# A change to a kernel

A Trainium2 kernel in Tile for eight cores. Each change is traced through the code before it is run; then its result is given, and at the end why.

## The inputs

From the reference program:

~~~python
kernel_name = 'mk_xattn_ffn_d1_seqx_r8_7290b5'
~~~

The reference program's inputs, by name, type and shape, before any split over the cores:

~~~text
x: bfloat16 [64, 64, 128]
ctx_1024: bfloat16 [64, 64, 128]
L0_xattn_ln_g: bfloat16 [128]
L0_xattn_ln_b: bfloat16 [128]
L0_xattn_cln_g: bfloat16 [128]
L0_xattn_cln_b: bfloat16 [128]
L0_xattn_Wq: bfloat16 [128, 1024]
L0_xattn_Wkv: bfloat16 [128, 128]
L0_xattn_Wo: bfloat16 [1024, 128]
L0_xattn_Wff1: bfloat16 [128, 1024]
L0_xattn_Wff2: bfloat16 [512, 128]
L0_ffn_ln1_g: bfloat16 [128]
L0_ffn_ln1_b: bfloat16 [128]
L0_ffn_ln2_g: bfloat16 [128]
L0_ffn_ln2_b: bfloat16 [128]
L0_ffn_wq: bfloat16 [128, 128]
L0_ffn_bq: bfloat16 [128]
L0_ffn_wk: bfloat16 [128, 128]
L0_ffn_bk: bfloat16 [128]
L0_ffn_wv: bfloat16 [128, 128]
L0_ffn_bv: bfloat16 [128]
L0_ffn_wo: bfloat16 [128, 128]
L0_ffn_bo: bfloat16 [128]
L0_ffn_gate_w: bfloat16 [128, 8]
L0_ffn_gate_b: bfloat16 [8]
L0_ffn_w1: bfloat16 [8, 128, 512]
L0_ffn_b1: bfloat16 [8, 512]
L0_ffn_w2: bfloat16 [8, 512, 128]
L0_ffn_b2: bfloat16 [8, 128]
~~~

## The kernel

This version passes the check below. Parts that the changes do not touch are left out, as marked.

~~~python
import numpy as np
from concourse import bass, mybir
F32 = mybir.dt.float32
BF16 = mybir.dt.bfloat16
ACTF = mybir.ActivationFunctionType
ALU = mybir.AluOpType
AX = mybir.AxisListType
EPS = 1e-5
ET = mybir.EngineType
MAN = {ET.PE, ET.Activation, ET.DVE, ET.Pool}
ENGS = (ET.PE, ET.Activation, ET.DVE, ET.Pool, ET.SP)
SH = ("core_a", "core_b", "hbm")
def _rearr(a, pat, sizes):
    def parse(t):
        groups, cur = [], None
        for tok in t.replace("(", " ( ").replace(")", " ) ").split():
            if tok == "(":
                cur = []
            elif tok == ")":
                groups.append(cur)
                cur = None
            elif cur is None:
# ... lines 23 to 48 left out
    def __init__(self, make, shape, dtype, tag=None):
        self.make, self.real, self.shape, self.dtype, self.tag = make, None, shape, dtype, tag
        self.free = int(np.prod(shape[1:]))
        self.writer = np.full((4, self.free), -1, dtype=np.int32)
        self.readers = []
        self.users = set()
        if tag is None:
            self.real = make()
    def tile(self):
        if self.real is None:
            self.real = self.make()
        return self.real
    def __getitem__(self, key):
        idx = np.arange(self.free).reshape([1] + list(self.shape[1:]))
        return View(self, (), idx, 0, self.shape[0])[key]
class View:
    def __init__(self, buf, ops, idx, p0, p1):
        self.buf, self.ops, self.idx, self.p0, self.p1 = buf, ops, idx, p0, p1
    def __getitem__(self, key):
        k = key if isinstance(key, tuple) else (key,)
        f, p0, p1 = k[0], self.p0, self.p1
        if f.start is not None or f.stop is not None:
            p0, p1 = self.p0 + (f.start or 0), (self.p0 + f.stop if f.stop is not None else p1)
        return View(self.buf, self.ops + (("__getitem__", (key,), {}),), self.idx[(slice(None),) + k[1:]], p0, p1)
    def rearrange(self, pat, **kw):
        return View(self.buf, self.ops + (("rearrange", (pat,), kw),), _rearr(self.idx, pat, kw), self.p0, self.p1)
    def unsqueeze(self, d):
        return View(self.buf, self.ops + (("unsqueeze", (d,), {}),), np.expand_dims(self.idx, d), self.p0, self.p1)
    def broadcast_to(self, shape):
        return View(self.buf, self.ops + (("broadcast_to", (shape,), {}),),
                    np.broadcast_to(self.idx, [1] + list(shape[1:])), self.p0, self.p1)
    def ap(self):
        a = self.buf.tile()
        for name, args, kw in self.ops:
            a = getattr(a, name)(*args, **kw)
        return a
    def mask(self):
        m = np.zeros((4, self.buf.free), dtype=bool)
        m[self.p0 // 32:(self.p1 + 31) // 32, self.idx.reshape(-1)] = True
        return m
    def n(self):
        return int(np.prod(self.idx.shape))
def raw(x):
    return x.ap() if isinstance(x, View) else x
class Op:
    __slots__ = ("eng", "fn", "dur", "deps", "done", "mode", "bufs", "bias", "t0", "cols", "conc", "grp", "n")
class Recorder:
    LAT, SAME, phase = {"PE": 0.2, "ACT": 0.19, "DVE": 0.17, "Pool": 0.1}, {"PE": 0.0, "ACT": 0.1, "DVE": 0.12, "Pool": 0.1}, 8.6
    def __init__(self, slots):
        self.log, self.slots, self.ops, self.direct, self.bias, self.ndma, self.tdma = [], slots, [], True, 0.0, 0, 0.0
        self.issued, self.t0, self.cyc, self.grp = 0, 0.0, 0.0007, 0
# ... lines 100 to 103 left out
        op.deps, op.bufs = set(), set()
# ... lines 105 to 127 left out
    def dma(self, eng, out, in_):
        nbytes = out.n() * (out.p1 - out.p0) * 2
        self.ndma += 1
        self.tdma = max(self.tdma, 1.9 + 0.36 * self.ndma) + nbytes / 345e3 + 0.02
        op = Op()
        op.eng, op.fn, op.dur, op.done, op.mode, op.bias = "DMA", None, 0.0, self.tdma, None, 0.0
        self.note(op, [], [out])
        eng.dma_start(out=out.ap(), in_=in_)
    def call(self, eng, dur, reads, fn):
        op = Op()
        op.eng, op.fn, op.dur, op.done, op.mode, op.bias = eng, fn, dur, None, None, self.bias
        self.note(op, reads, [])
    def add(self, eng, real, meth, args, kw):
        def fn():
            getattr(real, meth)(*[raw(a) for a in args], **{k: raw(v) for k, v in kw.items()})
# ... lines 143 to 146 left out
        op.eng, op.fn, op.done, op.mode, op.bias = eng, fn, None, None, self.bias
# ... lines 148 to 179 left out
    def flush(self, t0=0.0, trials=250, limit=1.3):
        ops, first = self.ops, self.issued
        macro, of = [], {}
# ... lines 183 to 244 left out
        for _, a, fin in order:
# ... lines 246 to 248 left out
        for _, a, _ in sorted(order):
# ... lines 250 to 253 left out
    def place(self, info, prio):
        n, eng, dur, preds, succ, ready0, psum, uses, pe, modes, t0 = info
        lat, same = self.LAT, self.SAME
# ... lines 257 to 265 left out
        mode, order, cols, end = "f", [], {}, t0
        streak = {}
        TICK = 3.413
        while len(order) < n:
# ... lines 270 to 294 left out
            if e == "PE":
                if modes[a] != mode:
                    st += 0.1
                    mode = modes[a]
                k = int((st + self.phase) / TICK)
                if k not in streak:
                    streak[k] = streak.get(k - 1, 0) + 1 if cols.get(k - 1, 0.0) >= 3250 else 0
                r = 1 / 1200.0 if streak[k] == 0 else (1 / 2400.0 if streak[k] == 1 else 1 / 1950.0)
                d = 0.0
                for nn, cc, cw in pe[a]:
                    d += max(0.026, nn * r / cc)
                    kk = int((st + d + self.phase) / TICK)
                    cols[kk] = cols.get(kk, 0.0) + cw
            fin = st + d
            free[e] = fin
            if fin > end:
                end = fin
            order.append((st, a, fin))
            for b in psum[a]:
                if b not in held:
# ... lines 315 to 321 left out
            for x in succ[a]:
                v = fin + (same if eng[x] == e else lat)[e]
                if v > rt[x]:
                    rt[x] = v
# ... lines 326 to 330 left out
    def __init__(self, rec, name, real):
        self._rec, self._name, self._real = rec, name, real
    def __getattr__(self, meth):
        return lambda *a, **k: self._rec.add(self._name, self._real, meth, a, k)
def input_shard_spec():
    return {"x": (SH, None, None), "ctx_1024": (SH, None, None)}
def kernel(tc, ins, outs):
    nc = tc.nc
    rec = Recorder({"mm": 8})
    V, S, G, T = Eng(rec, "DVE", nc.vector), Eng(rec, "ACT", nc.scalar), Eng(rec, "Pool", nc.gpsimd), Eng(rec, "PE", nc.tensor)
    out = outs[0]
    I = lambda n: ins["L0_" + n]
    with (
        tc.sbuf_pool(name="work", bufs=1) as sb,
        tc.sbuf_pool(name="rot", bufs=2) as rot,
        tc.psum_pool(name="ps", bufs=1) as pp,
    ):
        class cp:
            @staticmethod
            def tile(shape, dtype, name):
                return Buf(lambda: sb.tile(shape, dtype, name=name), shape, dtype)
        class rp:
            count = 0
            @staticmethod
            def tile(shape, dtype, name, tag=None, bufs=2):
                if rec.direct:
                    return Buf(lambda: rot.tile(shape, dtype, name=name, tag=tag or name, bufs=bufs), shape, dtype)
                rp.count += 1
                return cp.tile(shape, dtype, f"{name}_{rp.count}")
        wp = cp
        def ps(name, shape=(128, 512), dtype=F32, tag="mm", bufs=2):
            tag = "mm"
            return Buf(lambda: pp.tile(list(shape), dtype, name=name, tag=tag, bufs=rec.slots[tag]), shape, dtype, tag)
        ident = cp.tile([128, 128], BF16, name="ident")
        G.memset(ident[:], 1.0)
        G.affine_select(out=ident[:], in_=ident[:], pattern=[[-1, 128]], compare_op=ALU.is_equal,
                        fill=0.0, base=0, channel_multiplier=1)
        shift = cp.tile([128, 1], F32, name="shift")
        G.memset(shift[:], -32.0)
        onesc = cp.tile([128, 1], BF16, name="onesc")
        G.memset(onesc[:], 1.0)
        mhalf = cp.tile([128, 8], F32, name="mhalf")
        G.memset(mhalf[:], -0.5)
        xs = cp.tile([128, 4, 128], BF16, name="xs")
        cs = cp.tile([128, 4, 128], BF16, name="cs")
# ... lines 376 to 379 left out
        VA = ["xattn_ln_g", "xattn_ln_b", "xattn_cln_g", "xattn_cln_b"]
        VB = ["ffn_ln1_g", "ffn_ln1_b", "ffn_ln2_g", "ffn_ln2_b", "ffn_bq", "ffn_bk", "ffn_bv"]
        vra = cp.tile([4, 128], BF16, name="vra")
        for i, n in enumerate(VA):
            rec.dma(nc.sync if i < 2 else nc.scalar, vra[i:i + 1, :], I(n).rearrange("(o d) -> o d", o=1))
        rec.dma(nc.sync, xs[:, 2:4], xv[:, 2:4])
        rec.dma(nc.scalar, cs[:, 2:4], cv[:, 2:4])
        wkv = cp.tile([128, 128], BF16, name="wkv")
        rec.dma(nc.sync, wkv[:], I("xattn_Wkv")[:, :])
        wq1 = cp.tile([128, 1024], BF16, name="wq1")
        rec.dma(nc.sync, wq1[:], I("xattn_Wq")[:, :])
        wf1 = cp.tile([128, 1024], BF16, name="wf1")
        rec.dma(nc.sync, wf1[:], I("xattn_Wff1")[:, :])
        wo1 = cp.tile([128, 8, 128], BF16, name="wo1")
        rec.dma(nc.sync, wo1[:], I("xattn_Wo").rearrange("(c p) n -> p c n", p=128))
        wf2r = cp.tile([128, 4, 128], BF16, name="wf2r")
        rec.dma(nc.sync, wf2r[:], I("xattn_Wff2").rearrange("(p c) n -> p c n", c=4))
        wq2 = cp.tile([128, 128], BF16, name="wq2")
        wk2 = cp.tile([128, 128], BF16, name="wk2")
        wv2 = cp.tile([128, 128], BF16, name="wv2")
        wo2 = cp.tile([128, 128], BF16, name="wo2")
# ... lines 401 to 404 left out
        vrb = cp.tile([7, 128], BF16, name="vrb")
        for i, n in enumerate(VB):
            rec.dma(nc.sync, vrb[i:i + 1, :], I(n).rearrange("(o d) -> o d", o=1))
        bo_r = cp.tile([1, 128], BF16, name="bo_r")
        rec.dma(nc.sync, bo_r[:], I("ffn_bo").rearrange("(o d) -> o d", o=1))
        b1p = cp.tile([128, 512], BF16, name="b1p")
        b2p = cp.tile([128, 128], BF16, name="b2p")
        ohp = cp.tile([128, 512], BF16, name="ohp")
        for t in (b1p, b2p, ohp):
            G.memset(t[:], 0.0)
        rec.dma(nc.sync, b1p[0:8, :], I("ffn_b1")[:, :])
        rec.dma(nc.sync, b2p[0:8, :], I("ffn_b2")[:, :])
        gb_r = cp.tile([1, 8], BF16, name="gb_r")
        rec.dma(nc.sync, gb_r[:], I("ffn_gate_b").rearrange("(o d) -> o d", o=1))
        gw = cp.tile([128, 8], BF16, name="gw")
        rec.dma(nc.sync, gw[:], I("ffn_gate_w")[:, :])
        w1 = cp.tile([128, 8, 512], BF16, name="w1")
        w2 = cp.tile([128, 8, 4, 128], BF16, name="w2")
        rec.dma(nc.sync, w1[:], I("ffn_w1").rearrange("e d f -> d e f"))
        rec.dma(nc.sync, w2[:], I("ffn_w2").rearrange("e (p c) h -> p e c h", c=4))
        ones1 = cp.tile([1, 128], BF16, name="ones1")
        V.memset(ones1[:], 1.0)
        v1bd = cp.tile([128, 4, 2, 65], BF16, name="v1bd")
# ... lines 428 to 430 left out
        def vec_cols(rows, names, dst):
            vps = ps("vps", (128, 8), BF16)
            n = len(names)
            T.transpose(vps[:, 0:n], rows[:], ident[0:n, 0:n])
            V.tensor_copy(out=dst[:], in_=vps[:, 0:n])
            return {nm: dst[:, i:i + 1] for i, nm in enumerate(names)}
        def ln_stats(src, hf, name):
            st = rp.tile([128, 2, 6], F32, name="st_" + name, tag="lnst" + str(hf))
            mv = rp.tile([128, 2, 2], F32, name="mv_" + name, tag="lnmv" + str(hf))
            for k in range(2):
                V.bn_stats(out=st[:, k, :], in_=src[:, hf * 2 + k, :])
            for k in range(2):
                V.bn_aggr(out=mv[:, k, :], in_=st[:, k, :])
            return mv
        def rpow(items, hf, name):
            n = len(items)
            w = rp.tile([128, 2 * n], F32, name="w_" + name, tag=f"lnw{name}{hf}")
            r = rp.tile([128, 2 * n], F32, name="r_" + name, tag=f"lnr{name}{hf}")
            for i, (mv, a, b) in enumerate(items):
                V.tensor_scalar(out=w[:, 2 * i:2 * i + 2], in0=mv[:, :, 1], scalar1=a, scalar2=b, op0=ALU.mult, op1=ALU.add)
            G.tensor_tensor(out=r[:], in0=w[:], in1=mhalf[:, 0:2 * n], op=ALU.pow)
            return [r[:, 2 * i:2 * i + 2] for i in range(n)]
        def normalize(dst, src, hf, mv, r):
            for k in range(2):
                V.tensor_scalar(out=dst[:, hf * 2 + k, :], in0=src[:, hf * 2 + k, :], scalar1=mv[:, k, 0:1], scalar2=r[:, k:k + 1],
                                op0=ALU.subtract, op1=ALU.mult)
        def transpose2(src, hf, name):
            tp = ps("tp_" + name, (128, 2, 128), BF16)
            for k in range(2):
                T.transpose(tp[:, k, :], src[:, hf * 2 + k, :], ident[:])
            return tp[:].rearrange("p k t -> p (k t)")
        def hs(hf):
            return slice(hf * 256, hf * 256 + 256)
        zx = wp.tile([128, 4, 128], BF16, name="zx")
        zc = wp.tile([128, 4, 128], BF16, name="zc")
        xnT = wp.tile([128, 512], BF16, name="xnT")
        cnT = wp.tile([128, 512], BF16, name="cnT")
        vca = cp.tile([128, 4], F32, name="vca")
        wkk = cp.tile([128, 2, 64], BF16, name="wkk")
        col = {}
        def s_ln0(hf):
# ... lines 472 to 479 left out
            tpx = transpose2(zx, hf, "x")
            V.tensor_scalar(out=xnT[:, hs(hf)], in0=tpx, scalar1=col["xattn_ln_g"],
                            scalar2=col["xattn_ln_b"], op0=ALU.mult, op1=ALU.add)
            tpc = transpose2(zc, hf, "c")
            S.activation(out=cnT[:, hs(hf)], in_=tpc, func=ACTF.Identity,
                         scale=col["xattn_cln_g"], bias=col["xattn_cln_b"])
            if hf == 0:
                V.tensor_copy(out=wkk[:], in_=wkv[:, 0:64].unsqueeze(1).broadcast_to([128, 2, 64]))
            yield
        KT = wp.tile([128, 512], BF16, name="KT")
        QT = wp.tile([128, 8, 512], BF16, name="QT")
        def s_qkv1(hf):
            kps = ps("kps", (128, 256))
            T.matmul(kps[:], lhsT=wkk[:].rearrange("p a d -> p (a d)"), rhs=cnT[:, hs(hf)], start=True, stop=True)
            S.activation(out=KT[:, hs(hf)], in_=kps[:], func=ACTF.Copy, scale=0.125)
            vp = ps("vp1", (128, 2, 64))
            for k in range(2):
                t0 = hf * 256 + k * 128
                T.matmul(vp[:, k, :], lhsT=cnT[:, t0:t0 + 128], rhs=wkv[:, 64:128], start=True, stop=True)
            for b2 in range(2):
                sl = slice(b2 * 64, b2 * 64 + 64)
                V.tensor_copy(out=v1bd[sl, hf * 2:hf * 2 + 2, b2, 0:64], in_=vp[sl, :, :])
            yield 0.8
            for j in range(4):
                q = ps("qps", (128, 2, 256), tag="mm" if j % 2 else "st")
                for a in range(2):
                    hp = j * 2 + a
                    T.matmul(q[:, a, :], lhsT=wq1[:, hp * 128:(hp + 1) * 128], rhs=xnT[:, hs(hf)], start=True, stop=True)
                (V.tensor_copy if j == 3 else S.copy)(out=QT[:, j * 2:j * 2 + 2, hs(hf)], in_=q[:])
                yield 0.6
        OT = wp.tile([128, 4, 8, 128], BF16, name="OT")
        PT = wp.tile([128, 4, 2, 512], BF16, name="PT")
        def s_st1(p):
            for hh in range(2):
                h0 = hh * 64
                st = ps("st", tag="st", bufs=2)
                for b2 in range(2):
                    t0 = p * 128 + b2 * 64
                    T.matmul(st[b2 * 64:b2 * 64 + 64, :], lhsT=KT[h0:h0 + 64, t0:t0 + 64],
                             rhs=QT[h0:h0 + 64, :, t0:t0 + 64], start=True, stop=True)
                S.activation(out=PT[:, p, hh, :], in_=st[:], func=ACTF.Exp)
                yield 1.0
        def s_st1_safe(p):
            for hh in range(2):
                h0 = hh * 64
                st = ps("st", (128, 8, 64), tag="st", bufs=2)
                for b2 in range(2):
                    t0 = p * 128 + b2 * 64
                    for hp in range(8):
                        T.matmul(st[b2 * 64:b2 * 64 + 64, hp, :], lhsT=QT[h0:h0 + 64, hp, t0:t0 + 64],
                                 rhs=KT[h0:h0 + 64, t0:t0 + 64], start=True, stop=True)
                mx = rp.tile([128, 8], F32, name="mx")
                V.tensor_reduce(out=mx[:], in_=st[:], axis=AX.X, op=ALU.max)
                sm = rp.tile([128, 8, 64], F32, name="sm")
                V.tensor_tensor(out=sm[:], in0=st[:], in1=mx[:].unsqueeze(2).broadcast_to([128, 8, 64]), op=ALU.subtract)
                pe = rp.tile([128, 8, 64], BF16, name="pe")
                S.activation(out=pe[:], in_=sm[:], func=ACTF.Exp)
                for b2 in range(2):
                    sl = slice(b2 * 64, b2 * 64 + 64)
                    pt = ps("pt", (128, 8, 64), tag="st", bufs=2)
                    for hp in range(8):
                        T.matmul(pt[sl, hp, :], lhsT=pe[sl, hp, :], rhs=ident[sl, sl], start=True, stop=True)
                    V.tensor_copy(out=PT[sl, p, hh, :], in_=pt[sl].rearrange("p h i -> p (h i)"))
            yield 1.0
        rc1 = [wp.tile([128, 2, 2, 2, 4], F32, name=f"rc1_{h}") for h in range(2)]
        rc2 = [wp.tile([128, 2, 16], F32, name=f"rc2_{h}") for h in range(2)]
        def s_av1(p, q):
            On = rp.tile([128, 2, 2, 2, 64], BF16, name="On", bufs=4)
            Ons[p, q] = On
            rec = rc1[p // 2][:, p % 2, q]
            for h4 in range(2):
                ov = ps("ov", (128, 2, 2, 65))
                for hh in range(2):
                    c0 = (q * 2 + h4) * 128
                    T.matmul(ov[:, :, hh, :], lhsT=PT[:, p, hh, c0:c0 + 128], rhs=v1bd[:, p, :, :], start=True, stop=True)
                ovv = ov[:, :, :, :].rearrange("p b h c -> p (b h) c")
                V.reciprocal(out=rec[:, h4], in_=ovv[:, :, 64])
                V.tensor_tensor(out=On[:, h4].rearrange("p b h d -> p (b h) d"), in0=ovv[:, :, 0:64],
                                in1=rec[:, h4].unsqueeze(2).broadcast_to([128, 4, 64]), op=ALU.mult)
            yield 0.9
        Ons = {}
        def s_tr1(p, q):
            On = Ons[p, q]
            tp = ps("tpo", (128, 2, 2, 2, 64), BF16)
            for j in range(4):
                T.transpose(tp[:, j // 2, :, j % 2, :], On[:, j // 2, j % 2].rearrange("p h d -> p (h d)"), ident[:])
            S.copy(out=OT[:, p, 4 * q:4 * q + 4].rearrange("p h t -> p (h t)"), in_=tp[:].rearrange("p a c b i -> p (a c b i)"))
            yield 0.5
        def s_attn1(p):
            yield from s_av1(p, 0)
            yield from s_av1(p, 1)
            yield from s_tr1(p, 0)
            yield from s_tr1(p, 1)
        uT = wp.tile([128, 4, 512], BF16, name="uT")
        wf1v = wf1[:].rearrange("p (a f c) -> p a c f", a=2, c=4)
        def s_ffn(hf, j):
            gp, hps = ps("gp", (128, 2, 256))[:, :], ps("hps", (128, 2, 256))[:, :]
            for a in range(2):
                T.matmul(gp[:, a, :], lhsT=wf1v[:, 1, 2 * j + a], rhs=xnT[:, hs(hf)], start=True, stop=True)
            for a in range(2):
                T.matmul(hps[:, a, :], lhsT=wf1v[:, 0, 2 * j + a], rhs=xnT[:, hs(hf)], start=True, stop=True)
            th = rp.tile([128, 2, 256], BF16, name="th")
            S.activation(out=th[:], in_=gp, func=ACTF.Tanh, scale=0.5)
            u1 = rp.tile([128, 2, 256], BF16, name="u1")
            V.scalar_tensor_tensor(out=u1[:], in0=th[:], scalar=1.0, in1=gp, op0=ALU.add, op1=ALU.mult)
            V.tensor_tensor(out=uT[:, 2 * j:2 * j + 2, hs(hf)], in0=u1[:], in1=hps, op=ALU.mult)
            yield 1.2
        x1 = wp.tile([128, 4, 128], F32, name="x1")
        def s_out1(hf):
            h2 = slice(hf * 2, hf * 2 + 2)
            xo = ps("xo", (128, 2, 128))
            for k in range(2):
                p = hf * 2 + k
                for c in range(4):
                    T.matmul(xo[:, k, :], lhsT=uT[:, c, p * 128:(p + 1) * 128], rhs=wf2[:, c, :], start=(c == 0), stop=False)
                for hp in range(8):
                    T.matmul(xo[:, k, :], lhsT=OT[:, p, hp, :], rhs=wo1[:, hp, :], start=False, stop=(hp == 7))
            V.tensor_tensor(out=x1[:, h2], in0=xo[:], in1=xs[:, h2], op=ALU.add)
            yield 1.2
        z1 = wp.tile([128, 4, 128], BF16, name="z1")
        xp = wp.tile([128, 4, 128], F32, name="xp")
        hnT = wp.tile([128, 512], BF16, name="hnT")
        def s_ln1(hf):
            h2 = slice(hf * 2, hf * 2 + 2)
            mv1 = ln_stats(x1, hf, "x1")
            yield 1.2
# ... lines 606 to 609 left out
            tph = transpose2(z1, hf, "h")
            V.tensor_scalar(out=hnT[:, hs(hf)], in0=tph, scalar1=col["ffn_ln1_g"],
                            scalar2=col["ffn_ln1_b"], op0=ALU.mult, op1=ALU.add)
            normalize(xp, x1, hf, mv1, r1)
            G.tensor_tensor(out=xp[:, h2], in0=xp[:, h2], in1=cbc[:].unsqueeze(1).broadcast_to([128, 2, 128]), op=ALU.add)
            yield 1.0
        Qb = wp.tile([128, 512], BF16, name="Qb")
        Kb = wp.tile([128, 512], BF16, name="Kb")
        Qx = wp.tile([128, 4, 512], BF16, name="Qx")
        Kx = wp.tile([128, 4, 512], BF16, name="Kx")
        def s_qkv2(hf, safe=False):
            k2 = ps("k2", (128, 256))
            T.matmul(k2[:], lhsT=wk2[:], rhs=hnT[:, hs(hf)], start=True, stop=True)
            S.activation(out=Kb[:, hs(hf)], in_=k2[:], func=ACTF.Identity, bias=col["ffn_bk"])
            yield 0.6
            q2 = ps("q2", (128, 256))
            T.matmul(q2[:], lhsT=wq2[:], rhs=hnT[:, hs(hf)], start=True, stop=True)
            for m in range(4):
                if m < 2:
                    V.tensor_scalar(out=Qx[:, m, hs(hf)], in0=q2[:], scalar1=msk4s[:, m:m + 1], scalar2=bqm[:, m:m + 1], op0=ALU.mult, op1=ALU.add)
                else:
                    S.activation(out=Qx[:, m, hs(hf)], in_=q2[:], func=ACTF.Identity, scale=msk4s[:, m:m + 1], bias=bqm[:, m:m + 1])
            if safe:
                V.tensor_scalar(out=Qb[:, hs(hf)], in0=q2[:], scalar1=col["ffn_bq"], scalar2=8 ** -0.5, op0=ALU.add, op1=ALU.mult)
            yield 1.2
            v2 = ps("v2", (128, 2, 128))
            for k in range(2):
                t0 = hf * 256 + k * 128
                T.matmul(v2[:, k, :], lhsT=hnT[:, t0:t0 + 128], rhs=wv2[:], start=True, stop=True)
            for b2 in range(2):
                sl = slice(b2 * 64, b2 * 64 + 64)
                S.copy(out=v2bd[sl, hf * 2:hf * 2 + 2, :, b2, 0:16], in_=v2[sl, :, :].rearrange("p k (h c) -> p k h c", c=16))
            yield 0.5
        PT2 = wp.tile([128, 4, 2, 2, 4, 64], BF16, name="PT2")
        On2 = wp.tile([128, 4, 128], BF16, name="On2")
        OT2 = wp.tile([128, 4, 2, 64], BF16, name="OT2")
        def s_max2(hf):
            V.tensor_tensor(out=Kx[:, :, hs(hf)], in0=Kb[:, hs(hf)].unsqueeze(1).broadcast_to([128, 4, 256]), in1=mskx[:], op=ALU.mult)
            mmh = mm2[hf][:].rearrange("p (g a m) -> p g a m", g=4, m=4)
            for g in range(4):
                sps = ps("sps", (128, 2, 4, 64), tag="st", bufs=2)
                for pl in range(2):
                    for b2 in range(2):
                        t0 = (hf * 2 + pl) * 128 + b2 * 64
                        T.matmul(sps[b2 * 64:b2 * 64 + 64, pl], lhsT=Qb[g * 32:g * 32 + 32, t0:t0 + 64],
                                 rhs=Kx[g * 32:g * 32 + 32, :, t0:t0 + 64], start=True, stop=True,
                                 tile_position=(g * 32, b2 * 64))
                V.tensor_reduce(out=mmh[:, g, 0:2, :], in_=sps[:], axis=AX.X, op=ALU.max)
                yield 0.7
            mt = ps("mt", (128, 128), BF16)
            T.transpose(mt[:], mm2[hf][:], ident[:])
            D2 = rp.tile([128, 2, 4, 64], BF16, name="D2")
            V.tensor_tensor(out=D2[:], in0=mt[:].rearrange("p (b i) -> p b i", b=2).unsqueeze(2).broadcast_to([128, 2, 4, 64]),
                            in1=nd2[:].unsqueeze(1).broadcast_to([128, 2, 4, 64]), op=ALU.mult)
            D2s[hf] = D2
            yield 1.0
        D2s = {}
        def s_exp2(hf, safe=False):
            for g in range(4):
                r = slice(g * 32, g * 32 + 32)
                st2 = ps("st2", (128, 2, 4, 64), tag="st", bufs=2)
                for pl in range(2):
                    for b2 in range(2):
                        t0 = (hf * 2 + pl) * 128 + b2 * 64
                        o = st2[b2 * 64:b2 * 64 + 64, pl]
                        T.matmul(o, lhsT=Kb[r, t0:t0 + 64], rhs=Qx[r, :, t0:t0 + 64], start=True, stop=not safe,
                                 tile_position=(g * 32, b2 * 64))
                        if safe:
                            T.matmul(o, lhsT=sel2[r, pl, :], rhs=D2s[hf][r, b2], start=False, stop=True,
                                     tile_position=(g * 32, b2 * 64))
                if safe:
                    S.activation(out=PT2[:, g, hf], in_=st2[:], func=ACTF.Exp)
                else:
                    S.activation(out=PT2[:, g, hf], in_=st2[:], func=ACTF.Exp, bias=shift[:, 0:1])
                yield 0.9
        x2 = wp.tile([128, 4, 128], F32, name="x2")
        res = wp.tile([128, 4, 128], F32, name="res")
        def s_av2(hf):
            h2 = slice(hf * 2, hf * 2 + 2)
            rec2 = rc2[hf]
            for pl in range(2):
                p = hf * 2 + pl
                ov2 = ps("ov2", (128, 16, 17))
                for hp in range(8):
                    g, mh = hp // 2, hp % 2
                    T.matmul(ov2[:, 2 * hp:2 * hp + 2, :], lhsT=PT2[:, g, hf, pl, 2 * mh:2 * mh + 2, :].rearrange("p m i -> p (m i)"),
                             rhs=v2bd[:, p, hp], start=True, stop=True)
                V.reciprocal(out=rec2[:, pl], in_=ov2[:, :, 16])
                for hh in range(2):
                    sl = slice(hh * 64, hh * 64 + 64)
                    V.tensor_tensor(out=On2[sl, p].rearrange("p (g d) -> p g d", d=8), in0=ov2[sl, :, hh * 8:hh * 8 + 8],
                                    in1=rec2[sl, pl].unsqueeze(2).broadcast_to([64, 16, 8]), op=ALU.mult)
            yield 1.6
            tp2 = ps("tp2", (128, 2, 128), BF16)
            for k in range(2):
                T.transpose(tp2[:, k, :], On2[:, hf * 2 + k, :], ident[:])
            V.tensor_copy(out=OT2[:, h2].rearrange("p l h i -> p (l h i)"), in_=tp2[:].rearrange("p l t -> p (l t)"))
            yield 0.6
            ao = ps("ao", (128, 2, 128))
            for k in range(2):
                for b2 in range(2):
                    for hh in range(2):
                        T.matmul(ao[b2 * 64:b2 * 64 + 64, k, :], lhsT=OT2[:, hf * 2 + k, hh, :], rhs=wo2z[:, b2, hh, :],
                                 start=(hh == 0), stop=(hh == 1))
            V.tensor_tensor(out=x2[:, h2], in0=ao[:], in1=xp[:, h2], op=ALU.add)
            G.tensor_tensor(out=res[:, h2], in0=x1[:, h2], in1=x2[:, h2], op=ALU.add)
            yield 0.8
        z2 = wp.tile([128, 4, 128], BF16, name="z2")
        h2T = wp.tile([128, 512], BF16, name="h2T")
        oh = wp.tile([128, 4, 8], F32, name="oh")
        ohb = wp.tile([128, 4, 8], BF16, name="ohb")
        hm = wp.tile([128, 8, 512], BF16, name="hm")
        mid = wp.tile([128, 4, 512], BF16, name="mid")
        ob = [wp.tile([128, 128], BF16, name=f"ob{k}") for k in range(4)]
        w1v = w1[:].rearrange("p e (f c) -> p e c f", c=4)
        def s_gate(hf):
            h2 = slice(hf * 2, hf * 2 + 2)
            mv2 = ln_stats(x2, hf, "x2")
            yield 1.0
            (r3,) = rpow([(mv2, 1.0, EPS)], hf, "x2")
            normalize(z2, x2, hf, mv2, r3)
            yield 1.5
            tpz = transpose2(z2, hf, "z2")
            V.tensor_scalar(out=h2T[:, hs(hf)], in0=tpz, scalar1=col["ffn_ln2_g"],
                            scalar2=col["ffn_ln2_b"], op0=ALU.mult, op1=ALU.add)
            yield 1.0
            lps = ps("lps", (128, 2, 8))
            for k in range(2):
                t0 = hf * 256 + k * 128
                T.matmul(lps[:, k, :], lhsT=h2T[:, t0:t0 + 128], rhs=gw[:], start=True, stop=False)
                T.matmul(lps[:, k, :], lhsT=ones1[:], rhs=gb_r[:], start=False, stop=True)
            lmx = rp.tile([128, 2], F32, name="lmx")
            V.tensor_reduce(out=lmx[:], in_=lps[:], axis=AX.X, op=ALU.max)
            eq = rp.tile([128, 2, 8], F32, name="eq")
            V.tensor_tensor(out=eq[:], in0=lps[:], in1=lmx[:].unsqueeze(2).broadcast_to([128, 2, 8]), op=ALU.is_equal)
            V.tensor_tensor(out=eq[:], in0=eq[:], in1=iotaE[:].unsqueeze(1).broadcast_to([128, 2, 8]), op=ALU.mult)
            emx = rp.tile([128, 2], F32, name="emx")
            V.tensor_reduce(out=emx[:], in_=eq[:], axis=AX.X, op=ALU.max)
            V.tensor_tensor(out=ohb[:, h2], in0=eq[:], in1=emx[:].unsqueeze(2).broadcast_to([128, 2, 8]), op=ALU.is_equal)
            V.tensor_copy(out=oh[:, h2], in_=ohb[:, h2])
            yield 2.0
            otp = ps("otp", (8, 2, 128), BF16)
            for k in range(2):
                T.transpose(otp[:, k, :], ohb[:, hf * 2 + k, :], ident[:])
            V.tensor_copy(out=ohp[0:8, hs(hf)], in_=otp[:].rearrange("p k t -> p (k t)"))
            yield 0.5
        def s_mask(hf):
            for j in range(4):
                mk = ps("mk", (128, 2, 256), tag="st", bufs=2)
                for a in range(2):
                    T.matmul(mk[:, a, :], lhsT=selE[:, 2 * j + a, :], rhs=ohp[:, hs(hf)], start=True, stop=True)
                hb = h2T[:, hs(hf)].unsqueeze(1).broadcast_to([128, 2, 256])
                if j % 2 == 0:
                    V.tensor_tensor(out=hm[:, 2 * j:2 * j + 2, hs(hf)], in0=hb, in1=mk[:], op=ALU.mult)
                else:
                    mkb = rp.tile([128, 2, 256], BF16, name="mkb")
                    S.copy(out=mkb[:], in_=mk[:])
                    V.tensor_tensor(out=hm[:, 2 * j:2 * j + 2, hs(hf)], in0=hb, in1=mkb[:], op=ALU.mult)
                yield 0.7
        def mp_mm(mp, hf, j):
            for a in range(2):
                c = 2 * j + a
                T.matmul(mp[:, a, :], lhsT=b1p[:].rearrange("p (f c) -> p c f", c=4)[:, c], rhs=ohp[:, hs(hf)], start=True, stop=False)
                for e in range(8):
                    T.matmul(mp[:, a, :], lhsT=w1v[:, e, c], rhs=hm[:, e, hs(hf)], start=False, stop=(e == 7))
        def s_moe1(hf):
            rec.cyc = 0.00045
            for j in range(2):
                mp = ps("mp", (128, 2, 256))[:, :]
                mp_mm(mp, hf, j)
                if j % 2 == 0:
                    S.activation(out=mid[:, 2 * j:2 * j + 2, hs(hf)], in_=mp, func=ACTF.Relu)
                else:
                    V.tensor_scalar(out=mid[:, 2 * j:2 * j + 2, hs(hf)], in0=mp, scalar1=0.0, scalar2=None, op0=ALU.max)
                yield 2.5
        dg = [cp.tile([128, 8, 128], BF16, name=f"dg{k}") for k in range(4)]
        def s_diag(k):
            G.tensor_tensor(out=dg[k][:], in0=ident[:].unsqueeze(1).broadcast_to([128, 8, 128]),
                            in1=oh[:, k, :].unsqueeze(2).broadcast_to([128, 8, 128]), op=ALU.mult)
            yield 0.1
        def yp_mm(yp, k, e0, n, c, m=128):
            T.matmul(yp, lhsT=mid[:, c, k * 128:(k + 1) * 128], rhs=w2[:, e0:e0 + n, c, :], start=(c == 0), stop=(c == 3))
        def yo_mm(yo, k, ym, e0, n):
            if e0 == 0:
                T.matmul(yo[:], lhsT=ohp[:, k * 128:(k + 1) * 128], rhs=b2p[:], start=True, stop=False)
            for e in range(e0, e0 + n):
                T.matmul(yo[:], lhsT=dg[k][:, e, :], rhs=ym[:, e, :], start=False, stop=(e == 7))
        def s_moe2(k):
            ym = rp.tile([128, 8, 128], BF16, name="ym")
            for q in range(2):
                yp = ps("yp", (128, 4, 128))[:, :]
                for c in range(4):
                    yp_mm(yp, k, q * 4, 4, c)
                if q == 0:
                    V.tensor_copy(out=ym[:, 0:4, :], in_=yp)
                else:
                    S.copy(out=ym[:, 4:8, :], in_=yp)
                yield 1.2
            yo = ps("yo", (128, 128))
            yo_mm(yo, k, ym, 0, 8)
            V.tensor_tensor(out=ob[k][:], in0=yo[:], in1=res[:, k, :], op=ALU.add)
            yield 0.6
        def last_moe(send):
            mps = [ps("mp", (128, 2, 256))[:, :] for _ in range(2)]
            for j in range(2):
                mp_mm(mps[j], 1, j)
                if j == 0:
                    S.activation(out=mid[:, 0:2, hs(1)], in_=mps[0], func=ACTF.Relu)
                else:
                    V.tensor_scalar(out=mid[:, 2:4, hs(1)], in0=mps[1], scalar1=0.0, scalar2=None, op0=ALU.max)
            ym = [rp.tile([128, 8, 128], BF16, name="ym") for _ in range(2)]
            ya, yb, yc = [ps("yp", (128, 4, 128))[:, :] for _ in range(3)]
# ... lines 822 to 825 left out
            V.tensor_copy(out=ym[0][:, 0:4, :], in_=ya)
            S.copy(out=ym[0][:, 4:8, :], in_=yb)
            for c in range(4):
                yp_mm(yc, 3, 0, 4, c)
# ... lines 830 to 832 left out
            send(2)
            S.copy(out=ym[1][:, 0:4, :], in_=yc)
            yd, ye = [ps("yp", (128, 2, 128))[:, :] for _ in range(2)]
            for e0, yp in ((4, yd), (6, ye)):
                for c in range(4):
                    yp_mm(yp, 3, e0, 2, c)
            S.copy(out=ym[1][:, 4:6, :], in_=yd)
            V.tensor_copy(out=ym[1][:, 6:8, :], in_=ye)
            yo = ps("yo", (128, 128))
            yo_mm(yo, 3, ym[1], 0, 8)
            V.tensor_tensor(out=ob[3][:], in0=yo[:], in1=res[:, 3, :], op=ALU.add)
            send(3)
        bvb = cbc = mm2 = msk4 = mskx = msk4s = bqm = nd2 = pmx = red4 = red8 = sel2 = v2bd = vcb = wf2 = wo2z = iotaE = selE = None
        every = [sb.tile([128, 8, 128], BF16, name=f"every{k}") for k in range(4)]
        ov = out.rearrange("(r k b) s d -> k (b s) r d", r=8, b=2)
        with tc.collective(replica_groups=[list(range(8))], shared_outs=[t[:] for t in every], sems=4) as cc:
            def send(k):
                cc.remote_dma_broadcast_einops(every[k][:], ob[k][:].ap(), remote_sem=cc.sems[k], repeat="R p f -> S p R f")
            def store(k):
                cc.wait_inc(cc.sems[k], 16, acquire=[every[k][:]])
                nc.sync.dma_start(out=ov[k], in_=every[k][:])
            def consts1():
                nonlocal bvb, cbc, msk4, msk4s, bqm, pmx, v2bd, vcb, wf2, wo2z
                rec.t0 = 6.8
                wf2 = cp.tile([128, 4, 128], BF16, name="wf2")
                G.tensor_scalar(out=wf2[:], in0=wf2r[:], scalar1=0.5, scalar2=0.0, op0=ALU.mult, op1=ALU.add)
                vcb = cp.tile([128, 7], F32, name="vcb")
                col.update(vec_cols(vrb, VB, vcb))
                v2bd = cp.tile([128, 4, 8, 2, 17], BF16, name="v2bd")
                G.memset(v2bd[:], 0.0)
                for b2 in range(2):
                    G.memset(v2bd[b2 * 64:(b2 + 1) * 64, :, :, b2, 16:17], 1.0)
                msk4 = cp.tile([128, 4], F32, name="msk4")
                V.tensor_reduce(out=msk4[:], in_=ident[:].rearrange("p (g m d) -> p m g d", g=4, m=4), axis=AX.XY, op=ALU.add)
                msk4s = cp.tile([128, 4], F32, name="msk4s")
                V.tensor_scalar(out=msk4s[:], in0=msk4[:], scalar1=8 ** -0.5, scalar2=None, op0=ALU.mult)
                bqm = cp.tile([128, 4], F32, name="bqm")
                V.tensor_scalar(out=bqm[:], in0=msk4s[:], scalar1=col["ffn_bq"], scalar2=None, op0=ALU.mult)
                pmx = cp.tile([128, 2, 2, 128], BF16, name="pmx")
                G.memset(pmx[:], 0.0)
                idv = ident[:].rearrange("p (a h d) -> p h a d", h=2, d=8)
                for b2 in range(2):
                    for hh in range(2):
                        G.tensor_copy(out=pmx[:, b2, hh].rearrange("p (a b d) -> p a b d", b=2, d=8)[:, :, b2, :], in_=idv[:, hh])
                wo2z = cp.tile([128, 2, 2, 128], BF16, name="wo2z")
                wps = ps("wps", (128, 2, 2, 128))
                for b2 in range(2):
                    for hh in range(2):
                        T.matmul(wps[:, b2, hh, :], lhsT=pmx[:, b2, hh, :], rhs=wo2[:], start=True, stop=True)
                S.copy(out=wo2z[:], in_=wps[:])
                bvb = cp.tile([128, 128], BF16, name="bvb")
                V.tensor_copy(out=bvb[:], in_=col["ffn_bv"].broadcast_to([128, 128]))
                cps = ps("cps", (128, 128))
                T.matmul(cps[:], lhsT=bvb[:], rhs=wo2[:], start=True, stop=False)
                T.matmul(cps[:], lhsT=ones1[:], rhs=bo_r[:], start=False, stop=True)
                cbc = cp.tile([128, 128], F32, name="cbc")
                V.tensor_copy(out=cbc[:], in_=cps[:])
                rec.t0 = 0.0
                yield 0.5
            def consts2():
                nonlocal iotaE, selE
                rec.t0 = 6.8
                selE = cp.tile([128, 8, 128], BF16, name="selE")
                G.memset(selE[:], 1.0)
                G.affine_select(out=selE[:], in_=selE[:], pattern=[[-1, 8], [0, 128]], compare_op=ALU.is_equal,
                                fill=0.0, base=0, channel_multiplier=1)
                iotaE = cp.tile([128, 8], F32, name="iotaE")
                for e in range(8):
                    G.memset(iotaE[:, e:e + 1], float(8 - e))
                rec.t0 = 0.0
                yield 0.2
            def consts_safe():
                nonlocal mskx, mm2, nd2, red4, red8, sel2
                mskx = cp.tile([128, 4, 256], BF16, name="mskx")
                G.tensor_scalar(out=mskx[:], in0=msk4[:].unsqueeze(2).broadcast_to([128, 4, 256]), scalar1=1.0, scalar2=0.0, op0=ALU.mult, op1=ALU.add)
                sel2 = cp.tile([128, 2, 64], BF16, name="sel2")
                nd2 = cp.tile([128, 4, 64], BF16, name="nd2")
                red8 = cp.tile([128, 8], F32, name="red8")
                V.tensor_reduce(out=red8[:], in_=ident[:].rearrange("p (g q m) -> p q g m", g=4, m=4), axis=AX.XY, op=ALU.add)
                V.tensor_copy(out=sel2[:], in_=red8[:, 0:2].unsqueeze(2).broadcast_to([128, 2, 64]))
                red4 = cp.tile([128, 4], F32, name="red4")
                V.tensor_reduce(out=red4[:], in_=ident[:].rearrange("p (q m) -> p m q", m=4), axis=AX.X, op=ALU.add)
                V.tensor_scalar(out=nd2[:], in0=red4[:].unsqueeze(2).broadcast_to([128, 4, 64]), scalar1=-1.0, scalar2=None, op0=ALU.mult)
                mm2 = [cp.tile([128, 128], BF16, name="mm2")]
                for t in mm2:
                    G.memset(t[:], 0.0)
            flag4 = wp.tile([128, 4], F32, name="flag4")
            def check(hf):
                rs = (rc1[hf][:].rearrange("p a b c d -> p (a b c d)"), rc2[hf][:].rearrange("p a b -> p (a b)"))
                for n, r in enumerate(rs):
                    lo = rp.tile([128, 32], F32, name="lo")
                    V.tensor_scalar(out=lo[:], in0=r, scalar1=1e25, scalar2=None, op0=ALU.is_le)
                    f = flag4[:, 2 * hf + n:2 * hf + n + 1]
                    V.scalar_tensor_tensor(out=lo[:], in0=r, scalar=1e-30, in1=lo[:], op0=ALU.is_ge, op1=ALU.mult)
                    V.tensor_reduce(out=f, in_=lo[:], axis=AX.X, op=ALU.min)
            def flag_value():
                fb = wp.tile([128, 1], BF16, name="fb")
                V.tensor_reduce(out=fb[:], in_=flag4[:], axis=AX.X, op=ALU.min)
                fp = ps("fp", (1, 1))
                T.matmul(fp[:], lhsT=fb[:], rhs=onesc[:], start=True, stop=True)
                fi = wp.tile([1, 1], mybir.dt.int32, name="fi")
                V.tensor_copy(out=fi[:], in_=fp[:])
                return fi
            def chain(hf):
                a, b = 2 * hf, 2 * hf + 1
                for _ in s_ln0(hf):
                    pass
                for g in (s_ffn(hf, 0), s_qkv1(hf), s_ffn(hf, 1), s_st1(a), s_st1(b), s_av1(a, 0), s_av1(a, 1), s_tr1(a, 0), s_av1(b, 0),
                          s_tr1(a, 1), consts1() if hf == 0 else (), s_av1(b, 1), s_tr1(b, 0), s_tr1(b, 1),
                          s_out1(hf), s_ln1(hf), s_qkv2(hf), consts2() if hf == 0 else (), s_exp2(hf), s_av2(hf), s_gate(hf), s_mask(hf), s_diag(a), s_diag(b)):
                    yield from g
                check(hf)
            def moe(hf):
                for g in (s_moe1(hf), s_moe2(2 * hf), s_moe2(2 * hf + 1)):
                    yield from g
            def run(*gens):
                for g in gens:
                    for _ in g:
                        pass
            with tc.manual_schedule(engines=MAN):
# ... lines 953 to 961 left out
                rec.flush()
                rec.direct = True
            bad = nc.values_load(fi[0:1, 0:1].ap(), engines=ENGS) < 128
            with tc.If(bad, preferred_fallthrough_block=False) as branch:
                def rotate(t, split, **kw):
                    v = t[:].rearrange("p " + split, **kw)
                    a, b, n = v.idx.shape[1], v.idx.shape[3], v.idx.shape[2]
                    tmp = rp.tile([128, a, n, b], t.dtype, name="rot" + str(t.dtype), tag=f"rot{t.dtype}{a * n * b}", bufs=1)
                    V.tensor_copy(out=tmp[:, :], in_=v)
                    V.tensor_copy(out=v[:, :, 0:n - 1], in_=tmp[:, :, 1:n])
                    V.tensor_copy(out=v[:, :, n - 1:n], in_=tmp[:, :, 0:1])
# ... lines 973 to 979 left out
                with tc.For_i(0, 2):
                    run(s_out1(0), s_ln1(0), s_qkv2(0, True), s_max2(0), s_exp2(0, True), s_av2(0), s_gate(0), s_mask(0))
                    rotate(OT, split="(o k a) h t -> p o k (a h t)", o=1, k=2)
                    rotate(uT, split="c (k t) -> p c k t", k=2)
                    rotate(xs, split="(o k a) d -> p o k (a d)", o=1, k=2)
                    rotate(hm, split="e (k t) -> p e k t", k=2)
                    rotate(res, split="(o k a) d -> p o k (a d)", o=1, k=2)
                    rotate(oh, split="(o k a) e -> p o k (a e)", o=1, k=2)
                    rotate(ohp, split="(o k t) -> p o k t", o=1, k=2)
                run(s_diag(0), s_diag(1), s_diag(2), s_diag(3), moe(0))
                send(0)
# ... lines 991 to 1002 left out
~~~

## The check

Each version is built for the chip and then run in the instruction-level simulator with its race detector on. The run must end, and the outputs must be finite and agree with the reference within bounds. A version can fail by a data race, a semaphore race, a deadlock, NaN or inf, wrong values, a read of memory that it has not written, or a refusal by the build. The simulator fills memory that was never written with NaN and refuses most reads of bytes that still belong to an earlier tile. Tile gives a tile its slot at its first write; tiles of one tag take their slots in the order in which the code first writes them, while other ready work may be reordered; a deadlock over slots is found when the kernel is built.

## Change 1, to the kernel above

~~~diff
--- before.py
+++ after.py
@@ -717,7 +717,8 @@
         z2 = wp.tile([128, 4, 128], BF16, name="z2")
         h2T = wp.tile([128, 512], BF16, name="h2T")
         oh = wp.tile([128, 4, 8], F32, name="oh")
-        ohb = wp.tile([128, 4, 8], BF16, name="ohb")
+        ohb = wp.tile([128, 4, 4, 32], BF16, name="ohb")
+        G.memset(ohb[:], 0.0)
         hm = wp.tile([128, 8, 512], BF16, name="hm")
         mid = wp.tile([128, 4, 512], BF16, name="mid")
         ob = [wp.tile([128, 128], BF16, name=f"ob{k}") for k in range(4)]
@@ -745,27 +746,30 @@
             V.tensor_tensor(out=eq[:], in0=eq[:], in1=iotaE[:].unsqueeze(1).broadcast_to([128, 2, 8]), op=ALU.mult)
             emx = rp.tile([128, 2], F32, name="emx")
             V.tensor_reduce(out=emx[:], in_=eq[:], axis=AX.X, op=ALU.max)
-            V.tensor_tensor(out=ohb[:, h2], in0=eq[:], in1=emx[:].unsqueeze(2).broadcast_to([128, 2, 8]), op=ALU.is_equal)
-            V.tensor_copy(out=oh[:, h2], in_=ohb[:, h2])
+            for k in range(2):
+                V.tensor_scalar(out=ohb[:, hf * 2 + k, :, 0:8], in0=eq[:, k, :].unsqueeze(1).broadcast_to([128, 4, 8]),
+                                scalar1=emx[:, k:k + 1], scalar2=None, op0=ALU.is_equal)
+            V.tensor_copy(out=oh[:, h2], in_=ohb[:, h2, 0, 0:8])
             yield 2.0
-            otp = ps("otp", (8, 2, 128), BF16)
-            for k in range(2):
-                T.transpose(otp[:, k, :], ohb[:, hf * 2 + k, :], ident[:])
-            V.tensor_copy(out=ohp[0:8, hs(hf)], in_=otp[:].rearrange("p k t -> p (k t)"))
+            otp = ps("otp", (128, 2, 128), BF16)
+            for k in range(2):
+                T.transpose(otp[:, k, :], ohb[:, hf * 2 + k].rearrange("p g e -> p (g e)"), ident[:])
+            V.tensor_copy(out=ohp[:, hs(hf)], in_=otp[:].rearrange("p k t -> p (k t)"))
             yield 0.5
         def s_mask(hf):
-            for j in range(4):
-                mk = ps("mk", (128, 2, 256), tag="st", bufs=2)
-                for a in range(2):
-                    T.matmul(mk[:, a, :], lhsT=selE[:, 2 * j + a, :], rhs=ohp[:, hs(hf)], start=True, stop=True)
-                hb = h2T[:, hs(hf)].unsqueeze(1).broadcast_to([128, 2, 256])
-                if j % 2 == 0:
-                    V.tensor_tensor(out=hm[:, 2 * j:2 * j + 2, hs(hf)], in0=hb, in1=mk[:], op=ALU.mult)
-                else:
-                    mkb = rp.tile([128, 2, 256], BF16, name="mkb")
-                    S.copy(out=mkb[:], in_=mk[:])
-                    V.tensor_tensor(out=hm[:, 2 * j:2 * j + 2, hs(hf)], in0=hb, in1=mkb[:], op=ALU.mult)
-                yield 0.7
+            mks = [ps("mk", (128, 2, 256), tag="st", bufs=2) for _ in range(4)]
+            for e in range(8):
+                r = slice(e % 4 * 32, e % 4 * 32 + 32)
+                T.matmul(mks[e // 2][:, e % 2, :], lhsT=selE[r, e, :], rhs=ohp[r, hs(hf)],
+                         start=True, stop=True, tile_position=(e % 4 * 32, 0))
+            hb = h2T[:, hs(hf)].unsqueeze(1).broadcast_to([128, 2, 256])
+            for j, mk in enumerate(mks):
+                src = mk
+                if j % 2:
+                    src = rp.tile([128, 2, 256], BF16, name="mkb")
+                    S.copy(out=src[:], in_=mk[:])
+                V.tensor_tensor(out=hm[:, 2 * j:2 * j + 2, hs(hf)], in0=hb, in1=src[:], op=ALU.mult)
+                yield 1.0
         def mp_mm(mp, hf, j):
             for a in range(2):
                 c = 2 * j + a
@@ -893,9 +897,9 @@
                 nonlocal iotaE, selE
                 rec.t0 = 6.8
                 selE = cp.tile([128, 8, 128], BF16, name="selE")
-                G.memset(selE[:], 1.0)
-                G.affine_select(out=selE[:], in_=selE[:], pattern=[[-1, 8], [0, 128]], compare_op=ALU.is_equal,
-                                fill=0.0, base=0, channel_multiplier=1)
+                for g in range(4):
+                    r = slice(g * 32, g * 32 + 32)
+                    G.tensor_copy(out=selE[r], in_=ident[r, g * 32:g * 32 + 8].unsqueeze(2).broadcast_to([32, 8, 128]))
                 iotaE = cp.tile([128, 8], F32, name="iotaE")
                 for e in range(8):
                     G.memset(iotaE[:, e:e + 1], float(8 - e))
~~~

### Trace

1. The diff, hunk by hunk.
 - `ohb` grows from `[128, 4, 8]` to `[128, 4, 4, 32]` BF16 and gets `G.memset(ohb[:], 0.0)`.
 - `s_gate` writes four copies of the one-hot per token block with two `V.tensor_scalar` calls. It copies copy 0 to `oh`, transposes 128 columns into `otp` (128, 2, 128), and writes all 128 rows of `ohp`.
 - `s_mask` takes four `mk` tiles at once. It issues eight matmuls with K=32 at `tile_position=(e % 4 * 32, 0)`, then runs the copy and multiply loop.
 - `selE` is built from `ident` in four quadrants instead of by memset plus `affine_select`.

2. Who writes `ohb` before its first read? The memset covers all 128 elements of each of the four blocks. For hf=0, k=0 the `tensor_scalar` writes `ohb[:, 0, :, 0:8]`, four runs of 8 at step 32. The input `eq[:, 0, :]` is broadcast to [128, 4, 8], so the shapes match. `scalar1=emx[:, 0:1]` is a [128, 1] FP32 pointer scalar, which the Vector engine takes. For hf=1, k=1 the block is index 3, the last. Columns 8 to 31 of each group stay zero from the memset. The added growth is under 1 KiB per partition. This closes.

3. Is the one-hot value unchanged? `eq` holds 8-e at the maxima and 0 elsewhere, and `emx` is the larger of those, at least 1. Equality then gives exactly one 1 per token, as the removed `tensor_tensor` did. `oh[:, h2]` takes `ohb[:, h2, 0, 0:8]`, shape [128, 2, 8] on both sides. Closed.

4. What does `ohp` now hold? `otp[:, k, :]` is the transpose of a [128, 128] BF16 block, so row 32g+e carries expert e in copy g, and rows 32g+8 to 32g+31 are zero. `otp` takes 512 bytes per partition, inside one bank. The copy writes all 128 rows for columns `hs(hf)`.
 Do the other readers of `ohp` now count experts four times? In `mp_mm` the partner is `b1p`, and in `yo_mm` it is `b2p`. Both are zeroed by `G.memset(t[:], 0.0)` and then filled only in rows 0:8, so rows 32 to 39, 64 to 71 and 96 to 103 meet zeros. Both products stay right. The `rotate(ohp, ...)` line moves whole 128-row columns, so it carries the new rows too.

5. Is `selE` right? For g=0, `ident[0:32, 0:8]` puts a one at partition e, slot e. For g=3, `ident[96:128, 96:104]` puts a one at partition 96+e, slot e. Each is broadcast over 128 columns, and [32, 8, 128] agrees with `selE[r]`. The copies cover all four quadrants, so every byte is written. Input and output start in the same partitions, and both are in SBUF, which GPSIMD may access. Closed.

6. Are the mask matmuls arithmetically right? For e=0, r=0:32 and the sum over 32 rows picks `ohp[0]`. For e=5, r=32:64 and the one at partition 37 picks `ohp[37]`, expert 5 in copy 1. For e=7, r=96:128 and partition 103 gives expert 7. Output is `mks[e // 2][:, e % 2, :]`, 256 FP32 columns. The row position equals the operands' start partition, and the output starts at partition 0. The shapes are legal.

7. Do four `mk` tiles fit the slots? `ps` forces `tag = "mm"`, and `Recorder({"mm": 8})` gives eight. The first writes are recorded in the order e=0, 2, 4, 6, the order of the list, and each tile is released after its own copy or multiply. Four tiles held together stay under eight, and no `mk` waits for a later tile of the same loop. The placement code is partly left out (`flush`, `place`), but nothing printed forms a cycle.

8. Which banks do the eight writes hit? One `mk` is 2 × 256 × 4 = 2048 bytes per partition, exactly one bank.
 - e=0: row tile 0, bank of `mks[0]`, columns 0 to 255, all four quadrants.
 - e=1: row tile 32, the same bank, columns 256 to 511, all four quadrants.
 - e=2: row tile 64, `mks[1]`; e=3: row tile 96, `mks[1]`.
 - e=6 and e=7: row tiles 64 and 96, both into `mks[3]`.
 
 Each bank therefore gets two writes from different row tiles. Does anything order the pair? The lines between e=0 and e=1 contain no reader, no semaphore and no other engine. Both are plain TensorE instructions on one queue. The Trainium skill's tensor-engine page states that matmuls in distinct row groups run concurrently, starting about 4 ns apart, while 256 columns stream for over 100 ns. Its in-order completion does not keep the streams apart.

9. Is that overlap allowed on disjoint columns? The Trainium skill's PSUM page says different row tiles may not access one bank at the same time, that software must synchronise them, and that two such writes in one bank × quadrant raise a collision error at four or more FP32 columns. Here there are 256 columns and all four quadrants. Tile gives two TensorE instructions queue order only, which does not suffice across row tiles.
 Did the old code avoid this? The removed matmuls used full `selE[:, ...]` with K=128, one row tile only. In `s_exp2` one `st2` belongs to one g, so one row group per bank; its `tile_position` varies in the column alone inside a bank. In `s_st1` a fresh `st` is taken per `hh`. The new loop is the first printed place that mixes row groups in one bank.

10. Could neighbouring work separate the pair? The scheduler code is partly left out, so an instruction might be placed between them, but no printed line demands it. The pattern repeats four times per `s_mask` call, for both halves, and again in the direct code of the safe branch. Pairs across banks, such as e=1 and e=2, are harmless.

11. Remaining neighbours: `hb` reads `h2T`, written earlier in `s_gate`. `src` is `mk` for even j and the freshly copied `mkb` for odd j, each written before the multiply. No wait was lost with the removed block.

12. Weighing: the values, slots, shapes and initialisation all close. The remaining fault is the pair of concurrent row-tile writes into one PSUM bank, first met at e=0 and e=1 in `s_mask(0)`. The forecast is that the check reports a PSUM bank conflict.

Verdict before the run: it fails with a data race (chance of passing: 7 in 100).

### Result

The version failed with a data race.

~~~text
concourse.bass_interp.WorkerRaceCondition: Worker process crashed during simulation: 1 (exit code 1), 2 (exit code 1), 3 (exit code 1), 4 (exit code 1), 5 (exit code 1), 6 (exit code 1), 7 (exit code 1), 8 (exit code 1)
Worker 1 raised bass_rust.PsumBankConflict: PSUM bank conflict (core 0): PE WRITE(mk_898) and the earlier PE WRITE(mk_898) both use PSUM bank 1, partitions 0-31, and nothing orders them: the earlier instruction is PE instruction #554 and engine PE is only synchronized with PE instructions through #552. PSUM collision: two Tensor Engine matmuls from different row tiles (stationary operands at SBUF partitions 64 and 96, tiling mode 32x128) write the same PSUM bank quadrant (partitions 0-127 and 0-127) without ordering. The PE array runs different row tiles of one tiling mode concurrently; on trn [cut]
Prior Instruction I-899 :  PE Matmult wait:S[DVE_88]>=153 out=[dt.float32@mk_898_set:[[512, 128], [1, 256]]] in=[dt.bfloat16@ohp_153_set+32768:[[512, 32], [1, 256]], dt.bfloat16@selE_256_set+66304:[[1024, 32], [1, 128]]] start_tensor_calc=True stop_tensor_calc=True tile_size=(32, 128) tile_position=(64, 0) ldweights=False  layer=timed_kernel
Current Instruction I-900 :  PE Matmult out=[dt.float32@mk_898_set+256:[[512, 128], [1, 256]]] in=[dt.bfloat16@ohp_153_set+49152:[[512, 32], [1, 256]], dt.bfloat16@selE_256_set+99200:[[1024, 32], [1, 128]]] start_tensor_calc=True stop_tensor_calc=True tile_size=(32, 128) tile_position=(96, 0) ldweights=False  update:S[PE_88]+=2 layer=timed_kernel
Prior Instruction Traceback:
File "kernel.py", line 966, in kernel
rec.flush()
File "kernel.py", line 251, in flush
ops[j].fn()
File "kernel.py", line 142, in fn
getattr(real, meth)(*[raw(a) for a in args], **{k: raw(v) for k, v in kw.items()})
Current In
~~~

## Trying a fix

Steps 8 and 9 found this fault. The message catches it at `mk_898`: I-899 at `tile_position=(64, 0)` and I-900 at `(96, 0)`, experts 2 and 3. Each `mk` needs a single row tile; indexing it by `e // 2` supplies that and keeps K=32.

~~~diff
--- before.py
+++ after.py
@@ -760,7 +760,7 @@
             mks = [ps("mk", (128, 2, 256), tag="st", bufs=2) for _ in range(4)]
             for e in range(8):
-                r = slice(e % 4 * 32, e % 4 * 32 + 32)
+                r = slice(e // 2 * 32, e // 2 * 32 + 32)
                 T.matmul(mks[e // 2][:, e % 2, :], lhsT=selE[r, e, :], rhs=ohp[r, hs(hf)],
-                         start=True, stop=True, tile_position=(e % 4 * 32, 0))
+                         start=True, stop=True, tile_position=(e // 2 * 32, 0))
             hb = h2T[:, hs(hf)].unsqueeze(1).broadcast_to([128, 2, 256])
             for j, mk in enumerate(mks):
~~~

Experts 2j and 2j+1 now both use row tile 32j and bank j, so queue order suffices within a bank, and different row tiles meet only in different banks. Every quadrant of `selE` and `ohp` holds all eight experts, so expert 7 still selects row 103 and expert 5 now row 69. Slots and tile order are unchanged. The main risk is a later fault in the four-copy data or the safe branch that the abort hid; it looks small. Chance of passing: 90 in 100.

The patched version passed the check.

The run confirms that the bank conflict is gone; the patched version was not run on a chip. The patch cures the fault. It gives up the overlap inside each pair `e = 2j`, `2j + 1`, which now shares a row tile. The cause's "experts 2 and 3" is false: the `selE` offsets give 6 and 7. The forecast's "bank j" should read the bank of `mks[j]`: `mks[3]` lay in bank 1.

## Why change 1 failed

Different row tiles of one tiling mode may not write one bank × quadrant at the same time, and software must order them: the rule is in the message and on the Trainium skill's PSUM page. Before the change every mask matmul used all 128 rows, so a bank had a single row tile and queue order was enough. The fault is not the simulator's alone: the same page records status 1004 for such writes at four or more FP32 columns.

The trace in hindsight. Steps 8 and 9 decided it: two row tiles per bank, 256 columns, queue order only.

Step 12 is false in "first met at e=0 and e=1 in `s_mask(0)`" as far as the report goes: it names a pair at row tiles 64 and 96, and the offsets printed say which. For `selE`, 66304 = 64 × 1024 + 6 × 128 and 99200 = 96 × 1024 + 7 × 128, so the pair is e=6 and e=7, in `mks[3]`. For `ohp`, 32768 = 64 × 512 and 49152 = 96 × 512 leave column 0, so the half is hf=0 and `s_mask(0)` was right.

Step 7 rested partly on the left-out `flush` and `place`. A deadlock over slots is found when the kernel is built; change 1 reached the simulator and the patched version passed, which settles the slots. The order e=0, 2, 4, 6 of the first writes did not hold in the failing run: the first pair it met is e=6 and e=7 in `mks[3]`. The pass of the patched version also bears out, in the simulator, the one-hot copies and the parts of `selE` that it reads: copy g for experts 2g and 2g + 1.

To carry over. When matmuls use only part of the array's rows, list for each PSUM bank the row tiles that write it: two different row tiles of one tiling mode in one bank × quadrant need an ordering beyond the TensorE queue, disjoint columns or not.
